# A change to a kernel

A Trainium2 kernel in Tile for eight cores. Each change is traced through the code before it is run; then its result is given, and at the end why.

## The inputs

From the reference program:

~~~python
kernel_name = 'mk_xattn_ffn_d1_seqx_r4_4e5ba6'
~~~

The reference program's inputs, by name, type and shape, before any split over the cores:

~~~text
x: bfloat16 [8, 112, 256]
ctx_768: bfloat16 [8, 375, 192]
L0_xattn_Wq: bfloat16 [256, 256]
L0_xattn_bq: bfloat16 [256]
L0_xattn_Wk: bfloat16 [192, 256]
L0_xattn_bk: bfloat16 [256]
L0_xattn_Wv: bfloat16 [192, 256]
L0_xattn_bv: bfloat16 [256]
L0_xattn_Wo: bfloat16 [256, 256]
L0_xattn_bo: bfloat16 [256]
L0_ffn_W_exp: bfloat16 [256, 1024]
L0_ffn_b_exp: bfloat16 [1024]
L0_ffn_up_weights: bfloat16 [10, 512, 2, 2]
L0_ffn_up_bias: bfloat16 [1024]
L0_ffn_down_weights: bfloat16 [10, 512, 2, 2]
L0_ffn_W_con: bfloat16 [1024, 256]
L0_ffn_b_con: bfloat16 [256]
L0_ffn_down_bias: bfloat16 [256]
~~~

## The kernel

This version passes the check below.

~~~python
import numpy as np
import ml_dtypes
import concourse.bass as bass
from concourse import masks, mybir
BF = mybir.dt.bfloat16
F32 = mybir.dt.float32
ALU = mybir.AluOpType
ACTF = mybir.ActivationFunctionType
T, D, S, CK, H, DH = 112, 256, 375, 192, 16, 16
KP, NCH = 125, 3
I32 = mybir.dt.int32
ET = mybir.EngineType
LENG = [ET.PE, ET.Activation, ET.DVE]
ENGS = {ET.PE, ET.Activation, ET.DVE, ET.Pool, ET.SP}
ALLC = ("core_a", "core_b", "hbm")
def input_shard_spec():
    return {
        "x": (ALLC, None, None),
        "ctx_768": (ALLC, None, None),
        "L0_ffn_W_exp": (None, ALLC),
        "L0_ffn_b_exp": (ALLC,),
        "L0_ffn_up_bias": (ALLC,),
    }
def _block_consts():
    c = np.zeros((128, 7 * 128 + 127), np.float32)
    b, r = np.arange(128)[:, None] // 64, np.arange(128)[:, None] % 64
    i = np.arange(128)[None, :]
    for s in range(7):
        c[:, 128 * s : 128 * s + 128] = ((i >> (s + 1)) == (r >> s)) & (((i >> s) & 1) == b)
        n = 1 << s
        c[:, 896 + n - 1 : 896 + 2 * n - 1] = (r % n) == np.arange(n)[None, :]
    return c.astype(ml_dtypes.bfloat16)
def _sel_consts():
    c = np.zeros((8, 24, 4, 28), np.float32)
    for core in range(8):
        k0, k1, k2 = core & 1, (core >> 1) & 1, core >> 2
        for i0 in range(2):
            c[core, 8 + 2 * k1 + k0, 2 * k2 + i0, i0] = 1
            c[core, 12 + 2 * k2 + k1, 2 * i0 + k0, 14 + i0] = 1
            for i1 in range(2):
                c[core, 4 + 2 * i0 + k0, 2 * k1 + i1, 2 + 2 * i1 + i0] = 1
                c[core, 12 + 4 + 2 * k2 + i0, 2 * i1 + k1, 14 + 2 + 2 * i1 + i0] = 1
                for i2 in range(2):
                    c[core, 2 * i0 + i1, 2 * k0 + i2, 6 + 4 * i2 + 2 * i1 + i0] = 1
                    c[core, 12 + 8 + 2 * i1 + i0, 2 * i2 + k2, 14 + 6 + 4 * i2 + 2 * i1 + i0] = 1
    return c.reshape(8 * 24, 112).astype(ml_dtypes.bfloat16)
SAFE = 72.0
PIECES = ((0, 48), (48, 80), (80, 112))
QUARTER = float(0x3E800000)
def kernel(tc, ins, outs):
    nc = tc.nc
    out = outs[0]
    V, A, G, PE, SP = nc.vector, nc.scalar, nc.gpsimd, nc.tensor, nc.sync
    consts = _block_consts()
    ctab = nc.inline_tensor(np.ascontiguousarray(consts[:, 0:896]), name="ctab")
    dtab = nc.inline_tensor(np.ascontiguousarray(consts[:, 896:]), name="dtab")
    stab = nc.inline_tensor(_sel_consts(), name="stab")
    with (
        tc.sbuf_pool(name="sb", bufs=1) as sb,
        tc.psum_pool(name="ps", bufs=2) as psS,
        tc.psum_pool(name="po", bufs=1) as psO,
        tc.psum_pool(name="pm", bufs=2) as psM,
        tc.psum_pool(name="pf", bufs=1) as psF,
    ):
        def pm(shape, dt=F32):
            return psM.tile(shape, dt, name="pm")
        def pf(shape, dt=F32):
            return psF.tile(shape, dt, name="pf")
        def psc_tile(p=128):
            return psS.tile([p, 2, 512], F32, name="psc")
        def st(shape, dt, name):
            return sb.tile(shape, dt, name=name)
        x_sb = st([T + 1, D], BF, "x_sb")
        ctx_sb = st([KP, NCH, CK], BF, "ctx_sb")
        cst = st([128, 896], BF, "cst")
        dlt = st([128, 127], BF, "dlt")
        sel = st([24, 112], BF, "sel")
        wq = st([128, 2, D], BF, "wq")
        wk = st([96, 2, D], BF, "wk")
        wv = st([96, 2, D], BF, "wv")
        wo4 = st([128, 4, D], BF, "wo4")
        ones = st([KP, 32], BF, "ones")
        bcol = [st([128, 2], BF, f"bcol{i}") for i in range(2)]
        b32 = [st([128, 2], F32, f"b32{i}") for i in range(2)]
        bvb = st([KP, D], BF, "bvb")
        bxb = st([T, 2, D], BF, "bxb")
        bcd = st([T, D], F32, "bcd")
        x1c = st([T, D], F32, "x1c")
        wex = st([128, 2, 128], BF, "wex")
        wexT = st([128, 257], BF, "wexT")
        wco = st([128, 8, D], BF, "wco")
        upb = st([128, 1], BF, "upb")
        upf = st([128, 1], F32, "upf")
        ubc = st([128, 1], F32, "ubc")
        ubj = st([128, 8], F32, "ubj")
        callr = st([128, 8], F32, "callr")
        w789r = st([24, 512], BF, "w789r")
        wrow = st([14, 256], BF, "wrow")
        idt = st([128, 128], BF, "idt")
        hmask = st([128, 4], BF, "hmask")
        vaug = st([KP, NCH, H, 32], BF, "vaug")
        zer = st([128, 512], BF, "zer")
        dummy = st([1, 2], F32, "dummy")
        epst = st([T, 1], F32, "epst")
        hm8 = st([128, 8], BF, "hm8")
        hmf = st([128, 4], F32, "hmf")
        qs0 = st([128, T], BF, "qs0")
        qs1 = st([128, T], BF, "qs1")
        absb = st([128, 2], BF, "absb")
        kmax = [st([128, 1], F32, f"kmax{i}") for i in range(2)]
        qmax = [st([128, 1], BF, f"qmax{i}") for i in range(2)]
        hk = [st([128, 8], BF, f"hk{i}") for i in range(2)]
        bmax = [st([KP, 1], F32, f"bmax{i}") for i in range(2)]
        shf = st([KP, 1], F32, "shf")
        scl = st([1, 2], I32, "scl")
        sreg = [A.alloc_register(f"sreg{i}") for i in range(2)]
        idb = st([T + 1, T], BF, "idb")
        flag = st([1, 1], I32, "flag")
        ident = idt[:]
        ws = (ins["L0_ffn_up_weights"], ins["L0_ffn_down_weights"])
        g_s = st([128, 257], BF, "g_s")
        g_r = st([128, 8, 257], BF, "g_r")
        u_s = st([128, 257], BF, "u_s")
        u_r = st([128, 8, 257], BF, "u_r")
        d_s = st([128, D], BF, "d_s")
        d_r = st([128, 8, D], BF, "d_r")
        y_s = st([T, D], BF, "y_s")
        y_r = st([T, 8, D], BF, "y_r")
        kT = [st([128, KP * NCH], BF, f"kT{i}") for i in range(2)]
        qb = st([128, 2, 4, T], BF, "qb")
        ctxT = st([96, 2, KP * NCH], BF, "ctxT")
        xnT = st([128, 2, T], BF, "xnT")
        lden = [st([128, 2, T], F32, f"lden{i}") for i in range(2)]
        rden = [st([128, 2, T], F32, f"rden{i}") for i in range(2)]
        attnT = st([128, 4, T], BF, "attnT")
        xn2T = st([128, 2, T], BF, "xn2T")
        gT = st([128, 8, T], BF, "gT")
        def col(i):
            return ins[i].rearrange("(k p) -> p k", k=2)
        def lnorm(src, name, after_stats=None):
            sta = st([T, 6], F32, name + "st")
            mv = st([T, 2], F32, name + "mv")
            sd = st([T, 1], F32, name + "sd")
            rs = st([T, 1], F32, name + "rs")
            o = st([T, D], BF, name + "o")
            V.bn_stats(out=sta[:], in_=src)
            V.bn_aggr(out=mv[:], in_=sta[:])
            A.activation(sd[:], mv[:, 1:2], ACTF.Ln, bias=epst[:])
            A.activation(rs[:], sd[:], ACTF.Exp, scale=-0.5)
            if after_stats:
                after_stats()
            V.tensor_scalar(out=o[:], in0=src, scalar1=mv[:, 0:1], scalar2=rs[:], op0=ALU.subtract, op1=ALU.mult)
            return o
        cctx = tc.collective(
            replica_groups=[list(range(8))],
            shared_outs=[g_r[:], u_r[:], d_r[:], y_r[:]],
            sems=3 + len(PIECES),
        )
        with tc.manual_schedule(engines=ENGS), cctx as cc:
            def rowb(n, p):
                return ins[n].rearrange("(o n) -> o n", o=1).to_broadcast([p, D])
            V.memset(zer[:], 0.0)
            V.memset(wo4[:], 0.0)
            A.dma_start(out=x_sb[0:T], in_=ins["x"][0])
            SP.dma_start(out=ctx_sb[:], in_=ins["ctx_768"][0].rearrange("(p c) d -> p c d", c=NCH))
            A.dma_start(out=wk[:], in_=ins["L0_xattn_Wk"].rearrange("(k p) n -> p k n", k=2))
            A.dma_start(out=wq[:], in_=ins["L0_xattn_Wq"].rearrange("(k p) n -> p k n", k=2))
            masks.make_identity(nc, idt[:])
            G.dma_start(out=bcol[1][:], in_=col("L0_xattn_bk"))
            G.dma_start(out=bcol[0][:], in_=col("L0_xattn_bq"))
            G.memset(idb[96 : T + 1], 1.0)
            G.tensor_copy(idb[0:T], ident[0:T, 0:T])
            pid = SP.partition_id()
            for m in range(2):
                SP.dma_start(out=wrow[7 * m : 7 * m + 7, :], in_=ws[m][0:7, bass.ds(pid * 64, 64)].rearrange("s r a b -> s (r a b)"))
            SP.dma_start(out=dlt[:], in_=dtab[:, :])
            SP.dma_start(out=cst[:], in_=ctab[:, :])
            SP.dma_start(out=wv[:], in_=ins["L0_xattn_Wv"].rearrange("(k p) n -> p k n", k=2))
            for m in range(2):
                SP.dma_start(out=w789r[12 * m : 12 * m + 12, :], in_=ws[m][7:10].rearrange("s (q p) a b -> (s q) (p a b)", q=4))
            SP.dma_start(out=sel[:], in_=stab[bass.ds(pid * 24, 24), :])
            SP.dma_start(out=bvb[:], in_=rowb("L0_xattn_bv", KP))
            SP.dma_start(out=wex[:], in_=ins["L0_ffn_W_exp"].rearrange("(k p) n -> p k n", k=2))
            SP.dma_start(out=wexT[:, 256:257], in_=ins["L0_ffn_b_exp"].rearrange("(p o) -> p o", o=1))
            SP.dma_start(out=wco[:], in_=ins["L0_ffn_W_con"].rearrange("(g p) c -> p g c", g=8))
            for j in range(4):
                SP.dma_start(
                    out=wo4[32 * j : 32 * j + 16],
                    in_=ins["L0_xattn_Wo"].rearrange("(g j d) n -> j d g n", g=4, j=4)[j],
                )
            SP.dma_start(out=x_sb[T : T + 1], in_=ins["L0_xattn_bo"].rearrange("(o n) -> o n", o=1))
            SP.dma_start(out=upb[:], in_=ins["L0_ffn_up_bias"].rearrange("(p o) -> p o", o=1))
            for i, n in enumerate(("L0_ffn_b_con", "L0_ffn_down_bias")):
                SP.dma_start(out=bxb[:, i], in_=rowb(n, T))
            V.memset(dummy[:], 1.0)
            V.memset(vaug[:, :, :, 16:32], 0.0)
            V.memset(ones[:], 1.0)
            V.memset(epst[:], 1e-5)
            def fill(n, out):
                for i in range(2 * n):
                    PE.matmul(out[:, 64 * (i % 8) : 64 * (i % 8) + 64], zer[:, 0 : out.shape[0]], zer[:, 0:64], start=True, stop=True)
            A.add_instruction(mybir.InstLoadActFuncSet(name=nc.get_next_instruction_name(), engine=ET.Activation, act_func_set_id=6))
            V.tensor_reduce(out=hmask[:], in_=idt[:].rearrange("p (s h e) -> p h s e", s=2, h=4), axis=mybir.AxisListType.XY, op=ALU.max)
            V.tensor_reduce(out=hm8[:], in_=idt[:].rearrange("p (h e) -> p h e", e=16), axis=mybir.AxisListType.X, op=ALU.max)
            V.tensor_single_scalar(out=hm8[:], in_=hm8[:], scalar=-0.25, op=ALU.mult)
            def ctx_t():
                pcs = [pm([96, NCH, 128], BF), pf([96, NCH, 128], BF)]
                for k in range(2):
                    for c in range(NCH):
                        PE.transpose(pcs[k][:, c, 0:KP], ctx_sb[:, c, 96 * k : 96 * k + 96], ident[:KP, :KP])
                ctv = ctxT[:].rearrange("p k (c n) -> p k c n", c=NCH)
                return ctv, pcs
            def kproj(g, pk, k):
                PE.matmul(pk, wk[:, k, 128 * g : 128 * g + 128], ctxT[:, k], start=(k == 0), stop=(k == 1))
            def kevac(g, pk):
                V.tensor_scalar(out=kT[g][:], in0=pk, scalar1=b32[1][:, g : g + 1], scalar2=None, op0=ALU.add)
            def qproj(g, pq):
                for k in range(2):
                    PE.matmul(pq, wq[:, k, 128 * g : 128 * g + 128], xnT[:, k], start=(k == 0), stop=(k == 1))
            def qmask0():
                for h in (2, 3):
                    A.activation(qb[:, 0, h], qs0[:], ACTF.Identity, scale=hmf[:, h : h + 1])
                G.tensor_tensor(out=qb[:, 0, 1], in0=qs0[:], in1=hmask[:, 1:2].to_broadcast([128, T]), op=ALU.mult)
                V.tensor_scalar(out=qb[:, 0, 0], in0=qs0[:], scalar1=hmf[:, 0:1], scalar2=None, op0=ALU.mult)
            def kbound(i):
                V.tensor_reduce(out=kmax[i][:], in_=kT[i][:], axis=mybir.AxisListType.X, op=ALU.max, apply_absolute_value=True)
            def khead(i):
                V.tensor_scalar(out=hk[i][:], in0=hm8[:], scalar1=kmax[i][:], scalar2=None, op0=ALU.mult)
            def qbound(g, pq):
                V.tensor_reduce(out=qmax[g][:], in_=pq[:], axis=mybir.AxisListType.X, op=ALU.max, apply_absolute_value=True)
            def bound(g, pb):
                PE.matmul(pb, qmax[g][:].to_broadcast([128, KP]), hk[g][:], start=True, stop=False)
                PE.matmul(pb, absb[:, g : g + 1].to_broadcast([128, KP]), hk[g][:], start=False, stop=True)
            def least(i, pb):
                V.tensor_reduce(out=bmax[i][:], in_=pb, axis=mybir.AxisListType.X, op=ALU.min)
            def shift():
                V.tensor_scalar(out=shf[:], in0=bmax[0][:], scalar1=SAFE, scalar2=0.0, op0=ALU.add, op1=ALU.min)
            def scale(i):
                V.tensor_scalar(out=scl[:, i : i + 1], in0=bmax[i][0:1, :], scalar1=-SAFE, scalar2=QUARTER, op0=ALU.is_ge, op1=ALU.mult)
            def vproj(c, pv):
                for k in range(2):
                    PE.matmul(pv, ctxT[:, k, KP * c : KP * c + KP], wv[:, k], start=(k == 0), stop=(k == 1))
            def vevac(c, pv):
                V.tensor_tensor(
                    out=vaug[:, c, :, 0:16],
                    in0=pv.rearrange("p (h d) -> p h d", h=H),
                    in1=bvb[:].rearrange("p (h d) -> p h d", h=H),
                    op=ALU.add,
                )
            pe, ps = {}, {}
            def scores(g, c):
                psc = psc_tile(KP)
                for q in range(2):
                    PE.matmul(
                        psc[:, q, 0:448],
                        kT[g][64 * q : 64 * q + 64, KP * c : KP * c + KP],
                        qb[64 * q : 64 * q + 64, g],
                        start=True,
                        stop=True,
                    )
                ps[g, c] = psc
            def exps(g, c):
                psc = ps[g, c]
                pexp = st([KP, 8, T], BF, f"pexp{g}{c}")
                src, dst = psc[:, :, 0:448], pexp[:].rearrange("p (q h) t -> p q (h t)", q=2)
                if g == 0 and c == 0:
                    A.activation(dst, src, ACTF.Exp, bias=shf[:], scale=0.25)
                else:
                    A.activation(dst, src, ACTF.Exp, scale=sreg[g])
                pe[g, c] = pexp
            def pvmm(g, c, po):
                for w in range(2):
                    for q in range(2):
                        for j in range(4):
                            PE.matmul(
                                po[32 * j : 32 * j + 32, w, q],
                                ones[:] if w else vaug[:, c, 8 * g + 4 * q + j],
                                pe[g, c][:, 4 * q + j],
                                start=(c == 0 and w == 0 and q == 0),
                                stop=(c == 2 and w == 1 and q == 1),
                            )
            def log_den(g):
                A.activation(lden[g][:], po[g][:, 1], ACTF.Ln)
            def inv_den(g):
                A.activation(rden[g][:], lden[g][:], ACTF.Exp, scale=-1.0)
            def norm(g):
                V.tensor_tensor(out=attnT[:, 2 * g : 2 * g + 2], in0=po[g][:, 0], in1=rden[g][:], op=ALU.mult)
            wsel = st([128, 2, 2, 7], BF, "wsel")
            wexp = st([128, 508], BF, "wexp")
            c78 = st([128, 2, 2, 2], F32, "c78")
            call = st([128, 2, 2, 4], F32, "call")
            c7s = st([128, 2, 14], F32, "c7s")
            dc = st([128, 2, 8, 128], BF, "dc")
            ta = st([128, 2, 64], F32, "ta")
            tb = st([128, 2, 64], F32, "tb")
            mfull = st([128, 2, 128], BF, "mfull")
            mdT = st([128, 128], BF, "mdT")
            xs = st([128, 256], BF, "xs")
            def pick():
                pw = pf([128, 2, 14])
                for a in range(2):
                    for b in range(2):
                        PE.matmul(
                            pw[64 * b : 64 * b + 64, a],
                            wrow[:].rearrange("s (r e) -> s r e", e=4)[:, :, 2 * a + b],
                            idt[0:14, 0:14],
                            start=(a == 0),
                            stop=(a == 1),
                        )
                V.tensor_copy(wsel[:].rearrange("p a m s -> p a (m s)"), pw[:])
            def expand(lo, hi):
                for s in range(lo, hi):
                    n = 1 << s
                    G.tensor_tensor(
                        out=wexp[:, 4 * n - 4 : 8 * n - 4].rearrange("p (m a q) -> p m a q", m=2, a=2),
                        in0=wsel[:, :, :, s].rearrange("p a m -> p m a").unsqueeze(3).to_broadcast([128, 2, 2, n]),
                        in1=dlt[:, n - 1 : 2 * n - 1].unsqueeze(1).unsqueeze(1).to_broadcast([128, 2, 2, n]),
                        op=ALU.mult,
                    )
            def compose_mm():
                pfs = pf([128, 508])
                for s in range(7):
                    n = 1 << s
                    seg = slice(4 * n - 4, 8 * n - 4)
                    PE.matmul(pfs[:, seg], cst[:, 128 * s : 128 * s + 128], wexp[:, seg], start=(s == 0), stop=(s == 6))
                return pfs
            def compose(pfs, between):
                V.tensor_copy(ta[:, :, 0:2], pfs[:, 0:4].rearrange("p (m a) -> p m a", m=2))
                cur, nxt = ta, tb
                for s in range(1, 7):
                    if s in between:
                        between[s]()
                    n = 1 << s
                    dst = mfull if s == 6 else nxt
                    V.tensor_tensor(
                        out=dst[:, :, 0 : 2 * n].rearrange("p m (a q) -> p m a q", a=2),
                        in0=cur[:, :, 0:n].unsqueeze(2).to_broadcast([128, 2, 2, n]),
                        in1=pfs[:, 4 * n - 4 : 8 * n - 4].rearrange("p (m a q) -> p m a q", m=2, a=2),
                        op=ALU.mult,
                    )
                    cur, nxt = nxt, cur
            def cross_mm():
                pcs = pf([128, 28])
                for e in range(4):
                    PE.matmul(pcs[:], w789r[:].rearrange("r (p e) -> r p e", e=4)[:, :, e], sel[:, 28 * e : 28 * e + 28], start=(e == 0), stop=(e == 3))
                return pcs
            def cross_evac(pcs):
                V.tensor_copy(c7s[:], pcs[:].rearrange("p (m v) -> p m v", m=2))
            def cross():
                G.tensor_tensor(
                    out=c78[:],
                    in0=c7s[:, :, 2:6].rearrange("p m (a g) -> p m a g", a=2),
                    in1=c7s[:, :, 0:2].unsqueeze(2).to_broadcast([128, 2, 2, 2]),
                    op=ALU.mult,
                )
                G.tensor_tensor(
                    out=call[:],
                    in0=c7s[:, :, 6:14].rearrange("p m (a g) -> p m a g", a=2),
                    in1=c78[:].rearrange("p m a g -> p m (a g)").unsqueeze(2).to_broadcast([128, 2, 2, 4]),
                    op=ALU.mult,
                )
            def diags_v():
                for g in range(8):
                    V.tensor_scalar(out=dc[:, 0, g], in0=ident, scalar1=call[:].rearrange("p m a g -> p m (a g)")[:, 0, g : g + 1], scalar2=None, op0=ALU.mult)
            def diags():
                G.tensor_tensor(
                    out=dc[:, 1],
                    in0=ident.unsqueeze(1).to_broadcast([128, 8, 128]),
                    in1=call[:].rearrange("p m a g -> p m (a g)")[:, 1].unsqueeze(2).to_broadcast([128, 8, 128]),
                    op=ALU.mult,
                )
            def wex_t0():
                pw = pm([128, 2, 128], BF)
                for k in range(2):
                    PE.transpose(pw[:, k], wex[:, k], ident)
                return pw
            def wex_t1(pw):
                V.tensor_copy(wexT[:, 0:256].rearrange("p (k n) -> p k n", k=2), pw[:])
            def gmap():
                pg = pf([128, 257])
                PE.matmul(pg[:], mfull[:, 0], wexT[:], start=True, stop=True)
                V.tensor_copy(g_s[:], pg[:])
            def ei(b):
                return 4 * (b & 1) + 2 * ((b >> 1) & 1) + (b >> 2)
            psc0, psc1 = psc_tile(), psc_tile()
            fill(20, psc0[:, 0])
            ctv, pcs = ctx_t()
            fill(3, psc0[:, 1])
            G.tensor_copy(hmf[:], hmask[:])
            G.tensor_copy(b32[1][:], bcol[1][:])
            G.tensor_copy(b32[0][:], bcol[0][:])
            xn = lnorm(x_sb[0:T], "ln1", lambda: [V.tensor_copy(ctv[:, k], pcs[k][:, :, 0:KP]) for k in range(2)])
            pk = pm([128, KP * NCH])
            px = pm([128, 2, T], BF)
            kproj(0, pk[:], 0)
            kproj(0, pk[:], 1)
            for k in range(2):
                PE.transpose(px[:, k], xn[:, 128 * k : 128 * k + 128], ident[:T, :T])
            V.tensor_copy(xnT[:], px[:])
            A.activation(kT[0][:], pk[:], ACTF.Identity, bias=b32[1][:, 0:1])
            pk1 = psc1[:, 0, 0 : KP * NCH]
            pq = [psc1[:, 1, 0:T], pm([128, T])]
            pick()
            fill(3, psc0[:, 1])
            expand(0, 3)
            qproj(0, pq[0])
            kbound(0)
            V.scalar_tensor_tensor(out=absb[:], in0=b32[0][:], scalar=-1.0, in1=b32[0][:], op0=ALU.mult, op1=ALU.max)
            A.activation(qs0[:], pq[0], ACTF.Identity, bias=b32[0][:, 0:1])
            khead(0)
            qbound(0, qs0)
            qmask0()
            expand(3, 7)
            kproj(1, pk1, 0)
            kproj(1, pk1, 1)
            A.activation(kT[1][:], pk1, ACTF.Identity, bias=b32[1][:, 1:2])
            qproj(1, pq[1][:])
            A.activation(qs1[:], pq[1][:], ACTF.Identity, bias=b32[0][:, 1:2])
            fill(4, psc0[:, 1])
            pb0 = pm([KP, 8])
            bound(0, pb0[:])
            pb = psO.tile([KP, 2, D], F32, name="po")
            least(0, pb0[:])
            shift()
            scale(0)
            scores(0, 0)
            px7 = cross_mm()
            vproj(0, pb[:, 0])
            exps(0, 0)
            A.reg_load(sreg[0], scl[:, 0:1])
            vproj(1, pb[:, 1])
            scores(0, 1)
            exps(0, 1)
            cross_evac(px7)
            kbound(1)
            qbound(1, qs1)
            khead(1)
            vevac(0, pb[:, 0])
            G.tensor_tensor(out=qb[:, 1], in0=qs1[:].unsqueeze(1).to_broadcast([128, 4, T]), in1=hmask[:].unsqueeze(2).to_broadcast([128, 4, T]), op=ALU.mult)
            cross()
            diags()
            pfs = compose_mm()
            pb2 = pm([KP, 8])
            bound(1, pb2[:])
            pw = wex_t0()
            scores(0, 2)
            exps(0, 2)
            pv2 = pm([KP, D])
            vproj(2, pv2[:])
            def unsafe_flag():
                V.tensor_scalar(out=flag[:], in0=bmax[0][0:1, :], scalar1=bmax[1][0:1, :], scalar2=-SAFE, op0=ALU.min, op1=ALU.is_lt)
            compose(pfs, {2: lambda: least(1, pb2[:]), 3: unsafe_flag, 4: lambda: scale(1), 6: lambda: wex_t1(pw)})
            A.reg_load(sreg[1], scl[:, 1:2])
            scores(1, 0)
            exps(1, 0)
            unsafe = nc.values_load(flag[0:1, 0:1], engines=LENG, min_val=0, max_val=1)
            scores(1, 1)
            exps(1, 1)
            vevac(1, pb[:, 1])
            gmap()
            n = cc.remote_dma_broadcast_einops(g_r[:], g_s[:], remote_sem=cc.sems[0], repeat="R p f -> S p R f")
            scores(1, 2)
            exps(1, 2)
            vevac(2, pv2[:])
            diags_v()
            G.tensor_copy(upf[:], upb[:])
            G.tensor_copy(
                callr[:].rearrange("p (z y x) -> p z y x", z=2, y=2),
                call[:].rearrange("p m a g -> p m (a g)")[:, 0].rearrange("p (x y z) -> p z y x", x=2, y=2),
            )
            G.tensor_tensor(out=bcd[:], in0=bxb[:, 0], in1=bxb[:, 1], op=ALU.add)
            po = [psO.tile([128, 2, 2, T], F32, name="po"), psM.tile([128, 2, 2, T], F32, name="pm")]
            pvmm(0, 0, po[0])
            pvmm(0, 1, po[0])
            pmt = pf([128, 128], BF)
            PE.transpose(pmt[:], mfull[:, 1], ident)
            V.tensor_copy(mdT[:], pmt[:])
            pvmm(0, 2, po[0])
            px1 = pm([T, D])[:]
            pX = psc_tile()[:, 0, 0:D]
            def xmm(lo, hi):
                for g in range(lo, hi):
                    PE.matmul(pX, dc[:, 1, g], wco[:, g], start=(g == 0), stop=(g == 7))
            xmm(0, 3)
            PE.matmul(px1, idb[:], x_sb[:], start=True, stop=False)
            pvmm(1, 0, po[1])
            pvmm(1, 1, po[1])
            pvmm(1, 2, po[1])
            log_den(0)
            log_den(1)
            inv_den(1)
            inv_den(0)
            norm(1)
            norm(0)
            pus = pf([128, 256])
            with tc.If(unsafe > 0):
                sc = st([T, S], F32, "sc")
                mx = st([T, 1], F32, "mx")
                pr = st([T, S], BF, "pr")
                prT = st([KP, NCH, T], BF, "prT")
                sm = st([T, 1], F32, "sm")
                for h in range(H):
                    b, q, j = h // 4, h // 4 % 2, h % 4
                    ps1 = psO.tile([T, S], F32, name="po")[:]
                    PE.matmul(ps1, qb[64 * q : 64 * q + 64, h // 8, j], kT[h // 8][64 * q : 64 * q + 64], start=True, stop=True)
                    V.tensor_scalar(out=sc[:], in0=ps1, scalar1=0.25, scalar2=1e4, op0=ALU.mult, op1=ALU.min)
                    V.tensor_single_scalar(out=sc[:], in_=sc[:], scalar=-1e4, op=ALU.max)
                    V.tensor_reduce(out=mx[:], in_=sc[:], axis=mybir.AxisListType.X, op=ALU.max)
                    V.tensor_scalar(out=sc[:], in0=sc[:], scalar1=mx[:], scalar2=None, op0=ALU.subtract)
                    A.activation(sc[:], sc[:], ACTF.Exp)
                    V.tensor_reduce(out=sm[:], in_=sc[:], axis=mybir.AxisListType.X, op=ALU.add)
                    V.reciprocal(sm[:], sm[:])
                    V.tensor_scalar(out=pr[:], in0=sc[:], scalar1=sm[:], scalar2=None, op0=ALU.mult)
                    pt1 = psO.tile([KP, NCH, 128], BF, name="po")
                    for c in range(NCH):
                        PE.transpose(pt1[:, c, 0:T], pr[:, KP * c : KP * c + KP], ident[:T, :T])
                    V.tensor_copy(prT[:], pt1[:, :, 0:T])
                    po1 = psO.tile([128, T], F32, name="po")
                    for c in range(NCH):
                        PE.matmul(po1[32 * j : 32 * j + 32], vaug[:, c, h], prT[:, c], start=(c == 0), stop=(c == 2))
                    V.tensor_copy(attnT[32 * j : 32 * j + 32, b], po1[32 * j : 32 * j + 32])
            cc.wait_inc(cc.sems[0], n, acquire=[g_r[:]])
            def usum(k):
                for r in range(8):
                    PE.matmul(pus[:, 128 * k : 128 * k + 128], g_r[:, r, 128 * k : 128 * k + 128], dc[:, 0, ei(r)], start=(r == 0 and k == 0), stop=(r == 7 and k == 1))
            usum(0)
            V.tensor_tensor_reduce(
                out=ubj[:],
                in0=g_r[:, :, 256],
                in1=callr[:],
                scale=1.0,
                scalar=upf[:],
                op0=ALU.mult,
                op1=ALU.add,
                accum_out=ubc[:],
            )
            usum(1)
            for b in range(4):
                PE.matmul(px1, attnT[:, b], wo4[:, b], start=False, stop=(b == 3))
            V.tensor_copy(u_s[:, 256:257], ubc[:])
            A.copy(u_s[:, 0:256], pus[:])
            n1 = cc.remote_dma_broadcast_einops(u_r[:], u_s[:], remote_sem=cc.sems[1], repeat="R p f -> S p R f")
            xmm(3, 8)
            xn2 = lnorm(px1, "ln2", lambda: V.tensor_copy(xs[:], pX))
            pd = pf([128, 256])
            PE.matmul(pd[:], mdT[:], xs[:], start=True, stop=True)
            A.copy(d_s[:], pd[:])
            n3 = cc.remote_dma_broadcast_einops(d_r[:], d_s[:], remote_sem=cc.sems[2], repeat="R p f -> S p R f")
            A.activation(dummy[:, 1:2], epst[0:1, :], ACTF.Gelu)
            px2 = pm([128, 2, T], BF)
            for k in range(2):
                PE.transpose(px2[:, k], xn2[:, 128 * k : 128 * k + 128], ident[:T, :T])
            V.tensor_copy(xn2T[:], px2[:])
            V.tensor_tensor(out=x1c[:], in0=px1, in1=bcd[:], op=ALU.add)
            cc.wait_inc(cc.sems[1], n1, acquire=[u_r[:]])
            cc.wait_inc(cc.sems[2], n3, acquire=[d_r[:]])
            phs = [psc_tile(), psc_tile()]
            for hh in range(2):
                PE.matmul(phs[hh][:, 0, 0:448], ident, u_r[:, 4 * hh : 4 * hh + 4, 256:257].to_broadcast([128, 4, T]), start=True, stop=False)
            py = psO.tile([T, 512], F32, name="po")
            for hh in range(2):
                for g in range(4):
                    for k in range(2):
                        PE.matmul(phs[hh][:, 0, T * g : T * g + T], u_r[:, 4 * hh + g, 128 * k : 128 * k + 128], xn2T[:, k], start=False, stop=(g == 3 and k == 1))
                A.activation(gT[:, 4 * hh : 4 * hh + 4].rearrange("p g t -> p (g t)"), phs[hh][:, 0, 0:448], ACTF.Gelu)
            py = py[:, 0:D]
            for g in range(8):
                PE.matmul(py, gT[:, g], d_r[:, g], start=(g == 0), stop=(g == 7))
            V.tensor_tensor(out=y_s[:], in0=py, in1=x1c[:], op=ALU.add)
            ns = [cc.remote_dma_broadcast_einops(y_r[a:b], y_s[a:b], remote_sem=cc.sems[3 + i], repeat="R p f -> S p R f") for i, (a, b) in enumerate(PIECES)]
            for i, (a, b) in enumerate(PIECES):
                cc.wait_inc(cc.sems[3 + i], ns[i], acquire=[y_r[a:b]])
                (SP, A, SP)[i].dma_start(out=out[:, a:b].rearrange("r p f -> p r f"), in_=y_r[a:b])
~~~

## The check

Each version is built for the chip and then run in the instruction-level simulator with its race detector on. The run must end, and the outputs must be finite and agree with the reference within bounds. A version can fail by a data race, a semaphore race, a deadlock, NaN or inf, wrong values, a read of memory that it has not written, or a refusal by the build. The simulator fills memory that was never written with NaN and refuses most reads of bytes that still belong to an earlier tile. Tile gives a tile its slot at its first write; tiles of one tag take their slots in the order in which the code first writes them, while other ready work may be reordered; a deadlock over slots is found when the kernel is built.

## Change 1, to the kernel above

~~~diff
--- before.py
+++ after.py
@@ -196,9 +196,9 @@
             V.memset(vaug[:, :, :, 16:32], 0.0)
             V.memset(ones[:], 1.0)
             V.memset(epst[:], 1e-5)
-            def fill(n, out):
-                for i in range(2 * n):
-                    PE.matmul(out[:, 64 * (i % 8) : 64 * (i % 8) + 64], zer[:, 0 : out.shape[0]], zer[:, 0:64], start=True, stop=True)
+            def fill(n, out, w=64):
+                for i in range(n):
+                    PE.matmul(out[:, w * (i % 4) : w * (i % 4) + w], zer[:, 0 : out.shape[0]], zer[:, 0:w], start=True, stop=True)
             A.add_instruction(mybir.InstLoadActFuncSet(name=nc.get_next_instruction_name(), engine=ET.Activation, act_func_set_id=6))
             V.tensor_reduce(out=hmask[:], in_=idt[:].rearrange("p (s h e) -> p h s e", s=2, h=4), axis=mybir.AxisListType.XY, op=ALU.max)
             V.tensor_reduce(out=hm8[:], in_=idt[:].rearrange("p (h e) -> p h e", e=16), axis=mybir.AxisListType.X, op=ALU.max)
@@ -240,11 +240,11 @@
             def vproj(c, pv):
                 for k in range(2):
                     PE.matmul(pv, ctxT[:, k, KP * c : KP * c + KP], wv[:, k], start=(k == 0), stop=(k == 1))
-            def vevac(c, pv):
+            def vevac(c, n, pv):
                 V.tensor_tensor(
-                    out=vaug[:, c, :, 0:16],
-                    in0=pv.rearrange("p (h d) -> p h d", h=H),
-                    in1=bvb[:].rearrange("p (h d) -> p h d", h=H),
+                    out=vaug[:, c : c + n, :, 0:16],
+                    in0=pv.rearrange("p c (h d) -> p c h d", h=H),
+                    in1=bvb[:].rearrange("p (h d) -> p h d", h=H).unsqueeze(1).to_broadcast([KP, n, H, DH]),
                     op=ALU.add,
                 )
             pe, ps = {}, {}
@@ -269,16 +269,23 @@
                     A.activation(dst, src, ACTF.Exp, scale=sreg[g])
                 pe[g, c] = pexp
             def pvmm(g, c, po):
-                for w in range(2):
-                    for q in range(2):
-                        for j in range(4):
-                            PE.matmul(
-                                po[32 * j : 32 * j + 32, w, q],
-                                ones[:] if w else vaug[:, c, 8 * g + 4 * q + j],
-                                pe[g, c][:, 4 * q + j],
-                                start=(c == 0 and w == 0 and q == 0),
-                                stop=(c == 2 and w == 1 and q == 1),
-                            )
+                for q in range(2):
+                    for j in range(4):
+                        PE.matmul(
+                            po[32 * j : 32 * j + 32, 0, q],
+                            vaug[:, c, 8 * g + 4 * q + j],
+                            pe[g, c][:, 4 * q + j],
+                            start=(c == 0 and q == 0),
+                            stop=False,
+                        )
+                for j in range(4):
+                    PE.matmul(
+                        po[32 * j : 32 * j + 32, 1],
+                        ones[:],
+                        pe[g, c][:].rearrange("p (q j) t -> p j q t", q=2)[:, j],
+                        start=False,
+                        stop=(c == 2),
+                    )
             def log_den(g):
                 A.activation(lden[g][:], po[g][:, 1], ACTF.Ln)
             def inv_den(g):
@@ -383,9 +390,10 @@
             def ei(b):
                 return 4 * (b & 1) + 2 * ((b >> 1) & 1) + (b >> 2)
             psc0, psc1 = psc_tile(), psc_tile()
+            fill(10, psc0[:, 0], 128)
             fill(20, psc0[:, 0])
             ctv, pcs = ctx_t()
-            fill(3, psc0[:, 1])
+            fill(6, psc0[:, 1])
             G.tensor_copy(hmf[:], hmask[:])
             G.tensor_copy(b32[1][:], bcol[1][:])
             G.tensor_copy(b32[0][:], bcol[0][:])
@@ -401,7 +409,7 @@
             pk1 = psc1[:, 0, 0 : KP * NCH]
             pq = [psc1[:, 1, 0:T], pm([128, T])]
             pick()
-            fill(3, psc0[:, 1])
+            fill(6, psc0[:, 1])
             expand(0, 3)
             qproj(0, pq[0])
             kbound(0)
@@ -416,7 +424,7 @@
             A.activation(kT[1][:], pk1, ACTF.Identity, bias=b32[1][:, 1:2])
             qproj(1, pq[1][:])
             A.activation(qs1[:], pq[1][:], ACTF.Identity, bias=b32[0][:, 1:2])
-            fill(4, psc0[:, 1])
+            fill(8, psc0[:, 1])
             pb0 = pm([KP, 8])
             bound(0, pb0[:])
             pb = psO.tile([KP, 2, D], F32, name="po")
@@ -435,7 +443,7 @@
             kbound(1)
             qbound(1, qs1)
             khead(1)
-            vevac(0, pb[:, 0])
+            vevac(0, 2, pb[:])
             G.tensor_tensor(out=qb[:, 1], in0=qs1[:].unsqueeze(1).to_broadcast([128, 4, T]), in1=hmask[:].unsqueeze(2).to_broadcast([128, 4, T]), op=ALU.mult)
             cross()
             diags()
@@ -453,15 +461,18 @@
             A.reg_load(sreg[1], scl[:, 1:2])
             scores(1, 0)
             exps(1, 0)
+            po = [psO.tile([128, 2, 2, T], F32, name="po")]
+            pvmm(0, 0, po[0])
+            pvmm(0, 1, po[0])
             unsafe = nc.values_load(flag[0:1, 0:1], engines=LENG, min_val=0, max_val=1)
             scores(1, 1)
             exps(1, 1)
-            vevac(1, pb[:, 1])
+            vevac(2, 1, pv2[:].unsqueeze(1))
             gmap()
             n = cc.remote_dma_broadcast_einops(g_r[:], g_s[:], remote_sem=cc.sems[0], repeat="R p f -> S p R f")
             scores(1, 2)
             exps(1, 2)
-            vevac(2, pv2[:])
+            pvmm(0, 2, po[0])
             diags_v()
             G.tensor_copy(upf[:], upb[:])
             G.tensor_copy(
@@ -469,21 +480,18 @@
                 call[:].rearrange("p m a g -> p m (a g)")[:, 0].rearrange("p (x y z) -> p z y x", x=2, y=2),
             )
             G.tensor_tensor(out=bcd[:], in0=bxb[:, 0], in1=bxb[:, 1], op=ALU.add)
-            po = [psO.tile([128, 2, 2, T], F32, name="po"), psM.tile([128, 2, 2, T], F32, name="pm")]
-            pvmm(0, 0, po[0])
-            pvmm(0, 1, po[0])
             pmt = pf([128, 128], BF)
             PE.transpose(pmt[:], mfull[:, 1], ident)
             V.tensor_copy(mdT[:], pmt[:])
-            pvmm(0, 2, po[0])
             px1 = pm([T, D])[:]
             pX = psc_tile()[:, 0, 0:D]
             def xmm(lo, hi):
                 for g in range(lo, hi):
                     PE.matmul(pX, dc[:, 1, g], wco[:, g], start=(g == 0), stop=(g == 7))
+            po.append(pm([128, 2, 2, T]))
+            pvmm(1, 0, po[1])
             xmm(0, 3)
             PE.matmul(px1, idb[:], x_sb[:], start=True, stop=False)
-            pvmm(1, 0, po[1])
             pvmm(1, 1, po[1])
             pvmm(1, 2, po[1])
             log_den(0)
~~~

### Trace

1. Diff inventory, in order.
   - `fill`: `n` matmuls of width `w`, columns `w*(i%4)`; PSUM tile `psc0`.
   - `vevac(c, n, pv)`: `n` chunks of `vaug` in one VectorE instruction.
   - `pvmm`: the eight `ones` matmuls per chunk become four, each covering both `q`; the `start`/`stop` flags are rewritten.
   - Fill calls: `fill(10, psc0[:, 0], 128)` is added, and 3, 3, 4 become 6, 6, 8.
   - `vevac(0, 2, pb[:])` replaces the calls for chunks 0 and 1. Chunk 2 moves up to where chunk 1 was.
   - `po[0]` (tag `po`, one slot) is created after `exps(1, 0)`, and `pvmm(0, 0..2)` move earlier.
   - `po[1]` (tag `pm`, two slots) is created after `px1`, and `pvmm(1, 0)` precedes `xmm(0, 3)` and the `px1` matmul.

2. Fill. `psc0[:, 0]` is [128, 512] fp32, one bank.
   - At `w=128`, i=0 writes columns 0:128, i=3 writes 384:512, and i=9 writes 128:256. At `w=64` the columns stay within 0:256.
   - `zer[:, 0:128]` and `zer[:, 0:w]` lie inside the memset [128, 512].
   - Each matmul is its own `start=True, stop=True` group, and nothing printed reads `psc0`. Unwritten columns 256:512 of `psc0[:, 1]` therefore feed no instruction.

3. `vevac` shapes.
   - For `n=2`, `vaug[:, 0:2, :, 0:16]` is [125, 2, 16, 16]. `pb[:]` is [125, 2, 256], split to [125, 2, 16, 16]. `bvb` becomes [125, 16, 16], unsqueezed and broadcast to [125, 2, 16, 16], with `DH=16`.
   - For `n=1`, `pv2[:].unsqueeze(1)` is [125, 1, 256] and splits to [125, 1, 16, 16].
   - Is the operand rank legal on VectorE? `compose` already issues VectorE `tensor_tensor` with three free dims and a broadcast, [128, 2, 2, n]. `vaug`'s chunk step of 512 equals 16 × 32.
   - There is one PSUM input (`pb` or `pv2`); `bvb` is SBUF. The Trainium skill's PSUM page permits at most one PSUM tensor input per VectorE instruction, so this form is inside the rule.

4. Does `vevac(0, 2, pb[:])` read an unwritten half?
   - `vproj(0, pb[:, 0])` and `vproj(1, pb[:, 1])` are both issued before it, the second ahead of `scores(0, 1)`.
   - The second group's `start=True` clears has_written bits in the shared bank but not data, and the first group has ended. Both halves hold sums.
   - PE needs nothing from later VectorE work to reach `vproj(1)`, so the wait closes.

5. `pvmm` flags by hand, for `po[0]`, quadrant j=1.
   - c=0, q=0: `start=True` clears the bank's bits on partitions 32:64 and writes columns 0:112.
   - c=0, q=1: no start, bits clear, so columns 112:224 are overwritten.
   - `ones`: output `po[32:64, 1]` is [32, 2, 112], columns 224:448, bits clear, overwritten.
   - c=1: all 448 columns have set bits and accumulate. c=2 is the same, with `stop=True` on the last.
   - The four j values lie in four separate quadrants, so one clear cannot wipe another's sums. The PSUM page gives the zero region as bank × written quadrants, which agrees.
   - The moving operand `rearrange("p (q j) t -> p j q t", q=2)[:, j]` selects indices j and 4+j, shape [125, 2, 112]. These are the former `4*q+j` for both q, in output order. Its 224 columns fit one bank, and the values are unchanged.

6. Are the operands ready for the earlier `pvmm(0, 0)` and `pvmm(0, 1)`?
   - They read `vaug` chunks 0 and 1, written by `vevac(0, 2, pb[:])`, and `pexp00`, `pexp01`, written by `exps(0, 0)` and `exps(0, 1)`. All are earlier in the code, and columns 16:32 come from the early memset.
   - `pvmm(0, 2)` reads chunk 2 after `vevac(2, 1, ...)` and `pexp02` after `exps(0, 2)`. Tile tracks these tile accesses and adds the semaphores.

7. Slot `po`, one bank: can `po[0]` get it?
   - Its first write waits for the release of `pb`, whose last reader is now `vevac(0, 2, pb[:])`, before `compose` on VectorE. The old second reader, `vevac(1, pb[:, 1])`, is gone. Had it stayed after `pvmm`, PE would have waited on later VectorE work; here it does not.
   - The next `po` tiles, `ps1`, `pt1`, `po1` and `py`, come after `norm(0)`.

8. Could the queues cycle around the moved work?
   - PE order: `scores(1, 0)`, `pvmm(0, 0)`, `pvmm(0, 1)`, the load of `flag`, `scores(1, 1)`, `gmap` matmul, `scores(1, 2)`, `pvmm(0, 2)`.
   - VectorE order: `vevac(0, 2)`, `compose` with `least`, `unsafe_flag`, `scale(1)`, `wex_t1`, then the flag load, `vevac(2, 1)`, the `gmap` copy.
   - `compose` needs `pfs` and `pb2`, and `wex_t1` needs `pw`; all are issued on PE before `scores(0, 2)`. `pv2` takes a `pm` slot once `least(1, pb2)` frees `pb2`, and that wait depends only on earlier PE work.
   - `vevac(2, 1)` needs `vproj(2)`, which PE issues before `pvmm(0, 0)`. Even if chunk 2's write is made to wait on reads of `vaug`, those are the earlier `pvmm(0, 0)` and `pvmm(0, 1)`. No arrow points back.
   - ScalarE's order is unchanged, and none of its `exps` reads the output of a `pvmm`.

9. Tag `pm`, two slots. Does swapping the creation of `px1` and `po[1]` trap `px2`?
   - First writes run `pb2`, `pw`, `pv2`, then `po[1]` (by `pvmm(1, 0)`), then `px1`.
   - `po[1]` and `px1` take the slots left by `pw` (read by `wex_t1`) and `pv2` (read by `vevac(2, 1)`), both read earlier on VectorE.
   - `px2` comes while `px1` is still wanted by `x1c`, but `po[1]` is finished at `norm(1)`. The older of the two by first write is the dead one, so even a strict rotation by first write serves it.
   - `px1` and `po[1]` sit in different banks, so `px1`'s `start=True` cannot clear `po[1]`'s bits, nor the reverse. `pX` keeps its own `psc` tile, with `xmm(0, 3)` starting and `xmm(3, 8)` continuing.

10. Names and remaining readers. `po` is a list with one entry, and `po.append(pm([128, 2, 2, T]))` precedes `pvmm(1, 0, po[1])`, `log_den(1)` and `norm(1)`. The tile is 448 fp32, 1792 B, under one bank. Bank totals stay 4 + 1 + 2 + 1 = 8. No collective semaphore count or remote transfer is touched.

11. Weighing: no fault follows from the printed lines. The riskiest access is the early first write of `po[0]` into `pb`'s only slot, closed by `vevac(0, 2, pb[:])` standing ahead of it as the last reader of `pb`. Next is the merged `ones` matmul, closed by the per-quadrant `start` at c=0, q=0. The forecast is that the version should pass.

Verdict before the run: it passes the check (chance of passing: 92 in 100).

### Result

The version passed the check.

## Why change 1 passed

A near version read memory that it had not written, or went out of bounds:

~~~text
concourse.bass_interp.WorkerFailure: Worker process crashed during simulation: 1 (exit code 1), 2 (exit code 1), 3 (exit code 1), 4 (exit code 1), 5 (exit code 1), 6 (exit code 1), 7 (exit code 1), 8 (exit code 1)
Worker 1 raised RuntimeError: Attempt to read data for sbuf tensor vaug_139 (id: 36) accessed memory that's partially uninitialized
(The other workers' errors are in this exception's `raised`, and on stderr.)
~~~

From that version to this one:

~~~diff
--- before.py
+++ after.py
@@ -468,5 +468,4 @@
             scores(1, 1)
             exps(1, 1)
-            pvmm(0, 2, po[0])
             vevac(2, 1, pv2[:].unsqueeze(1))
             gmap()
@@ -474,4 +473,5 @@
             scores(1, 2)
             exps(1, 2)
+            pvmm(0, 2, po[0])
             diags_v()
             G.tensor_copy(upf[:], upb[:])
~~~

It holds because every `vaug` chunk is filled before a `pvmm` reads it. The early memset covers only `vaug[:, :, :, 16:32]`; columns 0:16 come from `vevac` alone. The easiest break is chunk 2. `pvmm(0, 2, po[0])` multiplies by `vaug[:, c, 8 * g + 4 * q + j]` with c=2, and that chunk is written by `vevac(2, 1, pv2[:].unsqueeze(1))`. Here the `vevac` stands earlier in the code, so Tile records a read after a write and makes PE wait for VectorE.

In the near version `pvmm(0, 2, po[0])` stood directly before that `vevac`. No earlier write to chunk 2's columns 0:16 existed, so no dependence could protect the read. The message says `vaug_139` is "partially uninitialized", which fits columns 16:32 set and 0:16 not. It names neither the chunk nor the instruction; they are chunk 2 and `pvmm(0, 2, po[0])`, because the only difference is the move of this call, and chunk 2 is all of `vaug` that it reads.

Chunks 0 and 1 are safe by the same rule: `vevac(0, 2, pb[:])` stands before `pvmm(0, 0, po[0])` and `pvmm(0, 1, po[0])`. The deciding rule, that dependences follow the traced order of the code, is Tile's; the order itself is in the code.

On a chip. No chip run of this version is shown, and a pass in the simulator leaves that open.

The trace in hindsight. Step 6 decided it: it placed `pvmm(0, 2)` after `vevac(2, 1, ...)` and noted that columns 16:32 come from the memset, which are the two facts behind the near version's failure. Step 11 ranked the `po` slot as riskiest and did not name the chunk 2 read, although step 6 had closed it.

Recounted: 4 + 1 + 2 + 1 = 8 banks, 448 × 4 = 1792 B, and 2 × 112 = 224 columns. The pass settles, for the simulator, the merged `ones` flags of step 5, the queue order of step 8 and the `pm` slots of step 9. Step 9 leaned on no unseen line; it covered strict rotation as well.

To carry over. When matmuls that consume a tile are moved earlier, check for each chunk that the instruction filling it still stands before them in the code, and that a memset of some columns is not taken for a write of the whole chunk.
